# A change to a kernel

A Trainium2 kernel in raw Bass. Each change is traced through the code before it is run; then its result is given, and at the end why.

## The inputs

From the reference program:

~~~python
kernel_name = 'mk_sandwich_d1_jaxref_r8_37dac5'
~~~

The reference program's inputs, by name, type and shape:

~~~text
L0_attn_x: float32 [2, 1024, 128]
L0_attn_gamma_in: float32 [128]
L0_attn_Wq: float32 [128, 1024]
L0_attn_Wk: float32 [128, 1024]
L0_attn_Wv: float32 [128, 1024]
L0_attn_gnn_w: float32 [2, 64, 64]
L0_attn_gnn_b: float32 [2, 64]
L0_attn_lin_w: float32 [64, 64]
L0_attn_lin_b: float32 [64]
L0_attn_Wo: float32 [1024, 128]
L0_attn_gamma_out: float32 [128]
L0_ffn_wqkv: float32 [2, 128, 1536]
L0_ffn_q_scale: float32 [2, 64]
L0_ffn_k_scale: float32 [2, 64]
L0_ffn_wo: float32 [2, 512, 128]
L0_ffn_ln_g: float32 [2, 128]
L0_ffn_ln_b: float32 [2, 128]
L0_ffn_w1: float32 [2, 128, 682]
L0_ffn_b1: float32 [2, 682]
L0_ffn_w2: float32 [2, 341, 128]
L0_ffn_b2: float32 [2, 128]
~~~

## The kernel

This version passes the check below. Parts that the changes do not touch are left out, as marked.

~~~python
from contextlib import ExitStack
import numpy as np
import concourse.bass as bass
from concourse import mybir
F32 = mybir.dt.float32
F32R = mybir.dt.float32r
BF16 = mybir.dt.bfloat16
ACT = mybir.ActivationFunctionType
ALU = mybir.AluOpType
AX = mybir.AxisListType
P = 128
NB, NT, DM = 2, 1024, 128
# ... lines 13 to 39 left out
    def wait_ge(self, sem, value):
        if self.met.get(id(sem), 0) < value:
            self.met[id(sem)] = value
            self.e.wait_ge(sem, value)
# ... lines 44 to 53 left out
def program(nc, I, OUT):
    with ExitStack() as ctx:
# ... lines 56 to 119 left out
        ylin = sb1([P, P])
# ... lines 121 to 231 left out
        a_lin = signal("a_lin", range(1, 5))
# ... lines 233 to 251 left out
        d_vb = signal("d_vb", by_pair)
# ... lines 253 to 260 left out
        d_o1 = signal("d_o1", halves)
# ... lines 262 to 264 left out
        d_lin = signal("d_lin", ["LW", "LB", "ylin"])
# ... lines 266 to 430 left out
            e.dma_start(linb[:], I["L0_attn_lin_b"].rearrange("(d a) -> d a", a=1)).then_inc(ld["lb"], 16)
            e.dma_start(x0[:, 8:16, :], x_tiles[:, 8:16, :]).then_inc(ld["xc"], 16)
            mrow(0)
            for t in range(1, NH):
                if t + 1 < NH:
                    part(t + 1)
                mrow(t)
                if t + 1 < NH:
                    double(t + 1)
                if t == 4:
                    e.dma_start(bandF, I["c_band"].rearrange("s p n -> p s n")).then_inc(ld["band"], 16)
                    e.dma_start(shm, I["c_shift"].rearrange("s p n -> p s n")).then_inc(ld["shm"], 16)
                    e.dma_start(gam_out[:], I["L0_attn_gamma_out"].rearrange("(a d) -> a d", a=1).broadcast_to([P, DM])).then_inc(ld["gout"], 16)
                if t == NH - 3:
                    tables(0)
                if t == NH - 2:
                    weights(0)
            q.wait_ge(*p_sc[NH - 2, NTL - 1])
            e.dma_start(wqkv0, I["L0_ffn_wqkv"][0]).then_inc(ld["wqkv0"], 16)
            for f in fence:
                q.wait_ge(*f[0])
            tables(1)
            e.dma_start(wqkv[1], I["L0_ffn_wqkv"][1]).then_inc(ld["wqkv1"], 16)
            weights(1)
            def values(a):
                l, k, b, kb = of(a)
                q.wait_ge(*a_vv[a])
                q.wait_ge(*p_o[a - 7])
                q.wait_ge(*d_fz["VS"])
                q.wait_ge(*p_o[a - 3])
                e.dma_start(VS[64:P, kb, :], V[0:64, kb, :]).then_inc(s_vs[a % 4], 16)
                if kb < 7:
                    e.dma_start(VS[0:64, kb + 1, :], V[64:P, kb, :]).then_inc(s_vs[a % 4], 16)
            def finish(g):
                l, k0, b, kb = of(4 * g)
                q.wait_ge(*d_res["out", g])
                e.dma_start(OUT[b].rearrange("(k p) d -> p k d", p=P)[:, kb:kb + 4, :], x0[:, k0:k0 + 4, :]).then_inc(s_out, 16)
            values(0)
            values(1)
            for k in range(NA + 1):
                if k + 2 < NA:
                    values(k + 2)
                if k == 26:
                    finish(4)
            finish(5)
            finish(6)
            finish(7)
            e.wait_ge(s_out, 16 * 4)
        def tensor(e):
            q = Queue(e)
            def turn(g, b):
                q.wait_ge(ld["id"], 16)
                q.wait_ge(*(d_ln["in", 4 * g] if g < 2 else w_ln["in", 4 * g + 2]))
                if g >= 2:
                    q.wait_ge(*d_o1[g + 3, 1])
                for r in range(4):
                    m = e.transpose(bank(b)[:, r * P:(r + 1) * P], xn[:, 4 * g + r, :], identF[:])
                m.then_inc(p_turn.up(g), 1)
            def values(g):
                q.wait_ge(ld["wv"], 16)
                for r in range(4):
                    m = e.transpose(bank(6 + g)[:, r * P:(r + 1) * P], Wv[:, (4 * g + r) * P:(4 * g + r + 1) * P], identF[:])
                m.then_inc(p_val.up(("T", g)), 1)
            def mixed(g):
                q.wait_ge(*a_val["T", 1])
                q.wait_ge(ld["w0"], 32)
                for r in range(4):
                    m = e.matmul(bank(6 + g)[:, r * P:(r + 1) * P], WvT[:, (4 * g + r) * P:(4 * g + r + 1) * P], w0d[:],
                                 start=True, stop=True)
                m.then_inc(p_val.up(("W", g)), 1)
            def head0(c):
                q.wait_ge(*d_turn[c])
                q.wait_ge(*w_wd[0])
                sl = slice(c * 512, (c + 1) * 512)
                for i in range(2):
                    b = bank(2 + 2 * i + c)
                    e.matmul(b, twins[:, i, 0, :], xh[:, sl], start=True, stop=False)
                    e.matmul(b, twins[:, i, 1, :], xh[:, sl], start=False, stop=False)
                    m = e.matmul(b, twins[:, i, 0, :], xl[:, sl], start=False, stop=True)
                m.then_inc(p_proj.up((0, c)), 1)
# ... lines 511 to 517 stand in the diff
                    q.wait_ge(ld["wo"], 16)
                    if g == 4:
                        q.wait_ge(*a_lin[3])
                    elif g > 1:
                        q.wait_ge(*a_lin[g - 2])
                    m = e.matmul(bank(b), LW[:], WO[0:DH, 4 * g - 4:4 * g, :], start=True, stop=True)
                else:
                    q.wait_ge(*a_lin[2])
                    for h in range(HA):
                        m = e.matmul(bank(b)[:, 0:P], LBc[:], WO[0:DH, h, :], start=(h == 0), stop=(h == HA - 1))
                m.then_inc(p_lin.up(g), 1)
            def proj(t, c, b):
                if t >= NH:
                    return
                x0_, x1_ = t // HA * NT + c * 512, t // HA * NT + (c + 1) * 512
                q.wait_ge(*d_turn[2 * (t // HA) + c])
                q.wait_ge(*w_wd[t])
                if t == 1:
                    q.wait_ge(*a_q0[c])
                    q.wait_ge(*d_low[0, c])
                else:
                    q.wait_ge(*a_eh[t - 2, 10 + c])
                W = WD[t % RB]
                e.matmul(bank(b), W[:, 0, :], xh[:, x0_:x1_], start=True, stop=False)
                e.matmul(bank(b), W[:, 1, :], xh[:, x0_:x1_], start=False, stop=False)
                e.matmul(bank(b), W[:, 0, :], xl[:, x0_:x1_], start=False, stop=True).then_inc(p_proj.up((t, c)), 1)
            def projv(t, c):
                if t >= NH or t % 2:
                    return
                b = t // HA
                q.wait_ge(*d_turn[2 * b + c])
                q.wait_ge(*w_wr[t])
                if c:
                    q.wait_ge(*d_vb[t + 1, 0])
# ... lines 552 to 558 stand in the diff
                    o = b * NT + (4 * c + k) * P
                    dst = bank(6, 2)[:, k * 2 * P:(k + 1) * 2 * P]
                    e.matmul(dst, xh[:, o:o + P], WR[:, 0, :], start=True, stop=False)
                    e.matmul(dst, xh[:, o:o + P], WR[:, 1, :], start=False, stop=False)
                    m = e.matmul(dst, xl[:, o:o + P], WR[:, 0, :], start=False, stop=True)
                m.then_inc(p_pv.up((t, c)), 1)
            def operands(t):
                if t:
                    q.wait_ge(*twice(t))
                else:
                    q.wait_ge(*d_low[0, 1])
                    q.wait_ge(*a_q0[1])
            def smax(t, k):
                if t >= NH:
                    return
                ib, c = UNITS[k]
                r, b = t % RB, k % 2
                operands(t)
                if k >= 2:
                    q.wait_ge(*d_max[t, k - 2])
                elif t:
                    q.wait_ge(*d_max[t - 1, 10 + k])
                else:
                    q.wait_ge(*d_turn[k])
                lo, hi = c * 512, min((ib + 1) * P, (c + 1) * 512)
                e.matmul(bank(b)[:, 0:hi - lo], Q1[r][:, ib * P:(ib + 1) * P], K1[r][:, lo:hi], start=True,
                         stop=True).then_inc(p_max.up((t, k)), 1)
            def awake(n):
                for _ in range(n):
                    e.matmul(bank(3), xh[:, 0:P], xh[:, 0:512], start=True, stop=True)
            def mrow(t):
                if t >= NH:
                    return
                q.wait_ge(*d_nm[t])
                q.wait_ge(ld["id"], 16)
                q.wait_ge(*(a_rt[t - 1, 1] if t else d_low[1, 0]))
                e.matmul(bank(4)[0:8, 0:P], nm[t % 2][:, 0, :], identF[:], start=True, stop=True).then_inc(p_row.up(t), 1)
            def scores(t, k):
                if t >= NH:
                    return
                r = t % RB
                c, jb, i0, n, o = tiles[k]
                q.wait_ge(*row_ready(t))
                operands(t)
                if k >= 2:
                    q.wait_ge(*a_eh[t, k - 2])
                elif t:
                    q.wait_ge(*(d_low[t + 1, k] if t + 1 < NH else a_eh[t - 1, 10 + k]))
                else:
                    q.wait_ge(*d_low[0, k])
                b = bank(2 + k % 2)
                e.matmul(b[:, 0:n], K1[r][:, jb * P:(jb + 1) * P], Q1[r][:, i0:i0 + n], start=True, stop=False)
                e.matmul(b[:, 0:n], K2[r][:, jb * P:(jb + 1) * P], Q2[r][:, i0:i0 + n], start=False,
                         stop=True).then_inc(p_sc.up((t, k)), 1)
            def av(t, k):
                if t >= NH:
                    return
                r = t % RV
                c, jb, i0, n, o = tiles[k]
                if k == 0:
                    q.wait_ge(*a_row[t])
                if k == 4:
                    q.wait_ge(*a_rt[t, 0])
                q.wait_ge(*d_el[t, k])
                q.wait_ge(*d_vl[t, 1])
                dst = bank(4)[0:66, i0 - c * 512:512]
                e.matmul(dst, VH[r][:, jb, :], Eh[:, o:o + n], start=(jb == 0), stop=False)
                e.matmul(dst, VL[r][:, jb, :], Eh[:, o:o + n], start=False, stop=False)
                m = e.matmul(dst, VH[r][:, jb, :], El[:, o:o + n], start=False, stop=(jb == 4 * c + 3))
                if jb == 4 * c + 3:
                    m.then_inc(p_av.up((t, c)), 1)
            def graph1(t, c):
                if t >= NH:
                    return
                q.wait_ge(*a_rt[t, c])
                q.wait_ge(ld["wg"], 48)
# ... lines 635 to 642 stand in the diff
                    q.wait_ge(*d_y[t - 2, 1])
                for k in range(4):
                    m = e.matmul(bank(6 + k // 2)[:, 130 * (k % 2):130 * (k % 2) + 130], RT[0:66, (4 * c + k) * P:(4 * c + k + 1) * P],
                                 WG[:], start=True, stop=True)
                m.then_inc(p_g1.up((t, c)), 1)
            def graph2(t, k):
                if not 0 <= t < NH:
                    return
                c, jb, i0, n, o = tiles[k]
                q.wait_ge(*d_f2[t, jb // 4])
                if k == 0:
                    q.wait_ge(*(d_p1[t - 1] if t else d_low[1, 1]))
                if k == 4:
                    q.wait_ge(*a_rt2[t, 0])
                dst = bank(5)[:, i0 - c * 512:512]
                e.matmul(dst, F2[:, jb, :], Eh[:, o:o + n], start=(jb == 0), stop=False)
                e.matmul(dst, F2[:, jb, :], El[:, o:o + n], start=False, stop=False).then_inc(p_hop.up((t, k)), 1)
                if jb == 4 * c + 3:
                    q.wait_ge(*d_gl[t, c])
                    for i in range(4):
                        m = e.matmul(bank(5)[:, i * P:(i + 1) * P], G2[:, 4 * c + i, :], identR[:], start=False, stop=(i == 3))
                    m.then_inc(p_hopend.up((t, c)), 1)
            def graph2b(t):
                if not 0 <= t < NH:
                    return
                q.wait_ge(*a_rt2[t, 1])
                q.wait_ge(ld["ww1"], 32)
                for k in range(8):
                    m = e.matmul(bank(5)[:, k * DH:(k + 1) * DH], RT2[:, k * P:(k + 1) * P], WW1[:], start=True, stop=True)
                m.then_inc(p_g2b.up(t), 1)
            def tailT(t, c):
                if t < 0:
                    return
                q.wait_ge(*a_ge2[t])
                q.wait_ge(*d_o1[t, 1])
                q.wait_ge(*(d_o1[t + 1, 1] if t + 1 < NH else d_y[t - 1, c]))
                if t in (4, 5) and c == 0:
                    q.wait_ge(*d_turn[t - 2])
                for k in range(4):
                    m = e.transpose(bank(6 + c)[:, k * P:(k + 1) * P], OF[t % 2][:, 4 * c + k, :], identF[:])
                m.then_inc(p_tT.up((t, c)), 1)
            def tail(t, c):
                if t < 0:
                    return
                q.wait_ge(*a_oft[t, c])
                q.wait_ge(*a_lin[4])
                for k in range(4):
                    m = e.matmul(bank(6 + c)[:, k * P:(k + 1) * P], OFT[:, (4 * c + k) * P:(4 * c + k + 1) * P], WO[:, t % HA, :],
                                 start=True, stop=True)
                m.then_inc(p_y.up((t, c)), 1)
            def xT(g, bk=FB):
                l, k0, b, kb = of(4 * g)
                q.wait_ge(*(d_nm[NH - 1] if g < 2 else fb_before(("xT", g))))
                if l == 0:
                    q.wait_ge(*(d_ln["mid", 2, k0] if b else w_ln["mid", 2, k0 + 2]))
                else:
                    q.wait_ge(*d_dn[g - 4])
                for r in range(4):
                    m = e.transpose(bank(bk)[:, r * P:(r + 1) * P], X[:, k0 + r, :], identF[:])
                m.then_inc(p_xT.up(g), 1)
            def qkv(a):
                l, k, b, kb = of(a)
                q.wait_ge(*a_xT[a // 4 if a else 1])
                q.wait_ge(ld[f"wqkv{l}"], 16)
                q.wait_ge(*(d_rm[a - 1] if a else a_eh[NH - 1, NTL - 2]))
                tok = HT[b][:, kb * P:(kb + 1) * P]
                e.matmul(bank(QB), tok, wqkv[l][:, 0:512], start=True, stop=True)
                e.matmul(bank(KB), tok, wqkv[l][:, 512:1024], start=True, stop=True).then_inc(p_qk.up(a), 1)
                if a >= 4:
                    q.wait_ge(*d_add[a - 4])
                elif a:
                    q.wait_ge(*a_vv[a - 1])
                e.matmul(bank(VB), tok, wqkv[l][:, 1024:1536], start=True, stop=True).then_inc(p_v.up(a), 1)
            turn(0, 0)
            turn(1, 1)
            head0(0)
            head0(1)
            values(0)
            values(1)
            proj(1, 0, 4)
            proj(1, 1, 5)
            smax(0, 0)
            smax(0, 1)
            mixed(0)
            mixed(1)
            smax(0, 2)
            smax(0, 3)
            projv(0, 0)
            awake(10)
            projv(0, 1)
            awake(8)
            for k in range(4, NTL):
                smax(0, k)
                awake(1)
            mrow(0)
            awake(8)
            for t in range(NH + 2):
                if t == NH:
                    xT(0, 0)
                    xT(1, 1)
                scores(t, 0)
                if t in (6, 7):
                    turn(t - 4, 6)
                scores(t, 1)
                graph2(t - 1, 9)
                graph2(t - 1, 6)
                graph2(t - 1, 8)
                smax(t + 1, 0)
# ... lines 751 to 776 stand in the diff
                smax(t + 1, 6)
                av(t, 1)
                graph2(t - 1, 10)
                av(t, 2)
                smax(t + 1, 7)
                av(t, 3)
                scores(t, 9)
                graph2(t - 1, 11)
                smax(t + 1, 8)
                scores(t, 10)
# ... lines 787 to 795 stand in the diff
                proj(t + 2, 0, 2)
                graph1(t, 0)
                graph2b(t - 1)
                if t == NH:
                    qkv(0)
                av(t, 9)
                av(t, 7)
                smax(t + 1, 11)
                proj(t + 2, 1, 3)
                av(t, 8)
                av(t, 10)
                av(t, 11)
                graph2(t, 0)
                smax(t + 1, 10)
                graph2(t, 2)
                graph1(t, 1)
                mrow(t + 1)
                graph2(t, 1)
                graph2(t, 3)
                graph2(t, 4)
                graph2(t, 5)
                graph2(t, 7)
            q.wait_ge(*a_eh[NH - 1, NTL - 1])
            for _ in range(3):
                e.matmul(bank(3), identF[:], WO[:, 0:4, :], start=True, stop=True)
            q.wait_ge(*d_y[NH - 1, 1])
            e.transpose(bank(7)[:, 0:P], identF[:], identF[:]).then_inc(fence[0].up(0), 1)
            for f in fence:
                q.wait_ge(*f[0])
            def qkT(a, i):
                if a >= NA:
                    return
                q.wait_ge(*(d_kn if i else d_rot)[a])
                q.wait_ge(*(a_qk[a, 0] if i else a_qk[a - 1, 1]))
                src = qr[a % 2]
                for c in range(4):
                    m = e.transpose(bank(TB)[:, c * P:(c + 1) * P], src[:, i * 512 + c * P:i * 512 + (c + 1) * P], identF[:])
                m.then_inc(p_tr.up((a, i)), 1)
            def scores2(a):
                if a >= NA:
                    return
                l, k, b, kb = of(a)
                q.wait_ge(*d_band[0])
                q.wait_ge(*a_qk[a, 1])
                q.wait_ge(*d_fz["KT"])
                edge = band[:, 0 if kb else 1, :].unsqueeze(1).broadcast_to([P, 4, P])
                for j in range(2):
                    q.wait_ge(*a_eT[a - 1, j])
                    rows = slice(64 * j, 64 * j + 64)
                    e.matmul(bank(SB + j).rearrange("p (c n) -> p c n", c=4), identB[:], edge, start=True, stop=False)
                    for c in range(4):
                        for w in range(2):
                            m = e.matmul(bank(SB + j)[64 * w:64 * w + 64, c * P:(c + 1) * P], QT[a % 2][rows, c, 64 * w:64 * w + 64],
                                         KT[b][rows, c, kb * P + 64 * w:kb * P + 64 * w + P], start=False, stop=(c == 3))
                    m.then_inc(p_s.up((a, j)), 1)
            def eT(a):
                if a >= NA:
                    return
                for j in range(2):
                    q.wait_ge(*a_ex[a, j])
                    q.wait_ge(*d_en[a, j])
                    for c in range(4):
                        m = e.transpose(bank(SB + j)[:, c * P:(c + 1) * P], E[a % 2][:, 4 * j + c, :], identF[:])
                    m.then_inc(p_te.up((a, j)), 1)
            def av2(a):
                if not 0 <= a < NA:
                    return
                l, k, b, kb = of(a)
                q.wait_ge(*a_oT[a - 1])
                q.wait_ge(*vs_ready(a))
                if kb:
                    q.wait_ge(*vs_ready(a - 1))
                else:
                    q.wait_ge(*d_fz["VS"])
                q.wait_ge(*a_vv[a])
                q.wait_ge(*a_eT[a, 1])
                for c in range(4):
                    for w, v in enumerate((VS, V)):
                        for j in range(2):
                            h = 2 * c + j
# ... lines 876 to 977 left out
        def scalar(e):
# ... lines 979 to 998 left out
            def linear(g, b):
                q.wait_ge(*p_lin[g])
                e.copy(WO[DH:P, 4 * g - 4:4 * g, :], bank(b)[DH:P].rearrange("p (h d) -> p h d", h=4)).then_inc(a_lin.up(g), 1)
# ... lines 1002 to 1044 left out
                q.wait_ge(*(d_sm if jb >= 4 * c else p_sc)[t, k])
                e.activation(Es[:, k % NS, 0:n], b[:, 0:n], ACT.Exp).then_inc(a_es.up((t, k)), 1)
                e.activation(Eh[:, o:o + n], b[:, 0:n], ACT.Exp).then_inc(a_eh.up((t, k)), 1)
            def av(t, c):
                if t >= NH:
                    return
                q.wait_ge(*p_av[t, c])
                q.wait_ge(*p_g1[t - 1, c])
                e.copy(RT[:, c * 512:(c + 1) * 512], bank(4)[0:66, :]).then_inc(a_rt.up((t, c)), 1)
            def feats(t, c):
                if t >= NH:
                    return
                u, ks = t % 2, slice(4 * c, 4 * c + 4)
                q.wait_ge(*d_pre[t, c])
                q.wait_ge(*w_p2[t - 2])
                e.activation(fF[u][:, ks, :], t1[:, ks, :], ACT.Gelu).then_inc(a_ge1.up((t, c)), 1)
                q.wait_ge(*a_ge1[t, c])
                q.wait_ge(*p_hop[t - 1, 11 if c else 6])
                e.copy(F2[:, ks, 0:DH], fF[u][:, ks, :]).then_inc(a_f2.up((t, c)), 1)
            def share(t, c):
                if not 0 <= t < NH:
                    return
                ks = slice(4 * c, 4 * c + 4)
                q.wait_ge(*w_gf[t, c])
                q.wait_ge(*p_hopend[t - 1, c])
                e.copy(G2[:, ks, 0:DH], gf[:, ks, :]).then_inc(a_g2.up((t, c)), 1)
            def hopend(t, c):
                if not 0 <= t < NH:
                    return
                q.wait_ge(*p_hopend[t, c])
                q.wait_ge(*p_g2b[t - 1])
                e.copy(RT2[:, c * 512:(c + 1) * 512], bank(5)).then_inc(a_rt2.up((t, c)), 1)
            def gelu2(t):
                if not 0 <= t < NH:
                    return
                q.wait_ge(*w_p2[t])
                q.wait_ge(*d_o1[t, 1])
                e.activation(OF[t % 2][:, :, DH:P], t3[:], ACT.Gelu).then_inc(a_ge2.up(t), 1)
            def tailT(t, c):
                if t < 0:
                    return
                q.wait_ge(*p_tT[t, c])
                q.wait_ge(*p_y[t - 1, 1])
                e.copy(OFT[:, c * 512:(c + 1) * 512], bank(6 + c)).then_inc(a_oft.up((t, c)), 1)
            def xT(g, bk=FB):
                l, k0, b, kb = of(4 * g)
                q.wait_ge(*p_xT[g])
                if g >= 4:
                    q.wait_ge(*p_v[4 * g - 16 + min(4, 7 - kb)])
                q.wait_ge(*d_fz[f"HT{b}"])
                e.copy(HT[b][0:64, kb * P:kb * P + 512], bank(bk)[0:64, :])
                e.copy(HT[b][64:P, kb * P + 1:kb * P + 513], bank(bk)[64:P, :]).then_inc(a_xT.up(g), 1)
            def square(a):
                q.wait_ge(*p_qk[a])
                q.wait_ge(*d_ss[a - 1])
                e.activation(sq, bank(QB, 2), ACT.Square).then_inc(a_sq.up(a), 1)
            q.wait_ge(*w_half[0])
            e.activation(fsc[:, 0:1], half[:, 0:1], ACT.Exp)
            turn(0)
            turn(1)
            head0(0)
            head0(1)
            values(0)
            values(1)
            proj(1, 0, 4)
            proj(1, 1, 5)
            mixed(0)
            mixed(1)
            projv(0, 0)
            projv(0, 1)
            mrow(0)
            for t in range(NH + 2):
                exp_table(t)
                if t == NH:
                    xT(0, 0)
                    xT(1, 1)
                scores(t, 0)
                if t in (6, 7):
                    turn(t - 4)
                scores(t, 1)
# ... lines 1125 to 1149 stand in the diff
                scores(t, 11)
                gelu_table(t)
                feats(t, 0)
                proj(t + 2, 1, 3)
                av(t, 1)
                share(t, 0)
                gelu2(t - 1)
                if t == NH:
                    square(0)
                mrow(t + 1)
                hopend(t, 0)
                feats(t, 1)
            e.copy(fsc[:, 0:1], identF[:, 0:1]).then_inc(fence[2].up(0), 1)
            for f in fence:
                q.wait_ge(*f[0])
            def values2(a):
                l, k, b, kb = of(a)
                q.wait_ge(*p_v[a])
                q.wait_ge(*p_o[a - 8])
                if a >= 8:
                    q.wait_ge(*vs_ready(a - 8))
                e.copy(V[:, kb, :], bank(VB)).then_inc(a_vv.up(a), 1)
            def qkT(a, i):
                if a >= NA:
                    return
                l, k, b, kb = of(a)
                q.wait_ge(*p_tr[a, i])
                q.wait_ge(*(p_s[a - 15, 1] if i else p_s[a - 2, 1]))
                dst = KT[b][:, :, DH + kb * P:DH + (kb + 1) * P] if i else QT[a % 2]
                e.copy(dst, bank(TB).rearrange("p (c n) -> p c n", c=4)).then_inc(a_qk.up((a, i)), 1)
            def exps(a):
                if a >= NA:
                    return
                u, w = a % 2, a % 3
                for j in range(2):
                    q.wait_ge(*d_mn[a, j])
                    q.wait_ge(*p_te[a - 2, 1])
                    q.wait_ge(*d_en[a - 2, 1])
                    for c in range(4):
                        n = 4 * j + c
                        m = e.activation(E[u][:, n, :], bank(SB + j)[:, c * P:(c + 1) * P], ACT.Exp, bias=nmx[u][:, n:n + 1],
                                         scale=sc8[w][:, n:n + 1], accum_out=Z[u][:, n:n + 1])
                    m.then_inc(a_ex.up((a, j)), 1)
            def eT(a):
                if a >= NA:
                    return
                for j in range(2):
                    q.wait_ge(*p_te[a, j])
                    q.wait_ge(*p_o[a - 2])
                    e.copy(ET[a % 2][:, 4 * j:4 * j + 4, :],
                           bank(SB + j).rearrange("p (c n) -> p c n", c=4)).then_inc(a_eT.up((a, j)), 1)
            def outT(a):
                if not 0 <= a < NA:
                    return
                q.wait_ge(*p_o[a])
                q.wait_ge(*p_wo[a - 1])
                e.copy(OT, bank(OB)).then_inc(a_oT.up(a), 1)
            def shift(g, b=FB):
                q.wait_ge(*p_sh[g])
                q.wait_ge(*p_hT[g - 1])
                e.copy(H[:, :, 64:P], bank(b)[:, 0:256].rearrange("p (r d) -> p r d", r=4)).then_inc(a_sh.up(g), 1)
            def hT(g):
                l = g // 4
                q.wait_ge(*p_hT[g])
                q.wait_ge(*p_up[g - 1, 2])
                q.wait_ge(ld[f"w{l}_"], 192)
                e.activation(HF, bank(FB), ACT.Identity, bias=lnp[l][:, 1:2], scale=lnp[l][:, 0:1]).then_inc(a_hf.up(g), 1)
            def gate(g, c, b=FB):
                l, n = g // 4, CH[c][1]
                q.wait_ge(*p_gate[g, c])
                q.wait_ge(*d_up[g - 1, 2])
                e.activation(GP[0:n, c, :], bank(b)[0:n, :], ACT.Identity, bias=b1[l][0:n, 3 + c:4 + c]).then_inc(a_gate.up((g, c)), 1)
            def gelu(g):
                n = CH[2][1]
                q.wait_ge(*a_gate[g, 2])
                e.activation(GP[:, 0:2, :], GP[:, 0:2, :], ACT.Gelu)
                e.activation(GP[0:n, 2, :], GP[0:n, 2, :], ACT.Gelu).then_inc(a_ge.up(g), 1)
            values2(0)
            square(1)
            values2(1)
# ... lines 1230 to 1416 left out
        def vector(e):
# ... lines 1418 to 1441 left out
            def linear(g, b):
                q.wait_ge(*p_lin[g])
                if g == 0:
                    q.wait_ge(ld["lb"], 16)
                    q.wait_ge(*d_zero["lw"])
                    e.tensor_copy(LW[:, DH:P], bank(b)[0:DH, 0:DH]).then_inc(d_lin.up("LW"), 1)
                    e.tensor_copy(LBc[:], linb[:].broadcast_to([DH, P])).then_inc(d_lin.up("LB"), 1)
                else:
                    e.tensor_copy(ylin[:], bank(b)[:, 0:P]).then_inc(d_lin.up("ylin"), 1)
                    q.wait_ge(*d_lin["ylin"])
                    began(0)
            def began(b):
                q.wait_ge(*d_turn[2 * b + 1])
                e.tensor_copy(Y[:, 8 * b:8 * b + 8, :], ylin[:].unsqueeze(1).broadcast_to([P, 8, P])).then_inc(d_began.up(b), 1)
# ... lines 1456 to 1470 left out
            def projv(t, c):
# ... lines 1472 to 1477 left out
                for i in range(2):
# ... lines 1479 to 1481 left out
                    e.tensor_tensor(vB[r][:, ks, :], pv[:, :, i, 0:DH], gb[:, 0:1, :].broadcast_to([P, 4, DH]), ALU.add).then_inc(d_vb.up((u, c)), 1)
# ... lines 1483 to 1521 left out
            def graph1(t, c):
# ... lines 1523 to 1548 left out
                e.tensor_tensor(four(t1[:, ks, :]), four(t1[:, ks, :]), pv[:, :, :, DH:P], ALU.add).then_inc(d_o1.up((t, c)), 1)
                q.wait_ge(*d_o1[t, c])
# ... lines 1551 to 1554 left out
                q.wait_ge(*d_vb[t, c])
# ... lines 1556 to 1601 left out
                elif s == 1:
                    q.wait_ge(*d_ln[key])
                    e.tensor_tensor(x0[:, k0:z, :], x0[:, k0:z, :], Y[:, k0:z, :], ALU.add).then_inc(d_res.up(("mid", k0)), 1)
            def squares(a):
                w = a % 3
                q.wait_ge(*a_sq[a])
                q.wait_ge(*d_sc8[a - 3])
                e.tensor_reduce(ss[w], sq.rearrange("p (s d) -> p s d", d=DH), AX.X, ALU.add).then_inc(d_ss.up(a), 1)
                q.wait_ge(*d_ss[a])
                e.tensor_scalar(ss[w], ss[w], 1e-24, None, ALU.max).then_inc(d_s2.up(a), 1)
            def rotate(a):
                l, k, b, kb = of(a)
                u = a % 2
                pv = bank(QB, 2).rearrange("p (s h d) -> p s h d", s=2, d=DH)
                r4 = qr[u].rearrange("p (s h d) -> p s h d", s=2, d=DH)
                t4 = tm.rearrange("p (s h d) -> p s h d", s=2, d=DH)
                q.wait_ge(*a_sq[a])
                q.wait_ge(*w_tab[l])
                q.wait_ge(*p_tr[a - 2, 1])
                q.wait_ge(*d_rot[a - 1])
                e.tensor_tensor(r4, pv, tabl[l][:, 0, kb, :, :].unsqueeze(2).broadcast_to([P, 2, 8, DH]), ALU.mult)
                for hf in range(2):
                    m = e.tensor_tensor(t4[:, :, :, 32 * hf:32 * hf + 32], pv[:, :, :, 32 - 32 * hf:64 - 32 * hf],
                                        tabl[l][:, 1, kb, :, 32 * hf:32 * hf + 32].unsqueeze(2).broadcast_to([P, 2, 8, 32]), ALU.mult)
                m.then_inc(d_rm.up(a), 1)
                q.wait_ge(*d_rm[a])
                e.tensor_tensor(qr[u], qr[u], tm, ALU.add).then_inc(d_rot.up(a), 1)
            gammas = {}
            e.memset(w0d[:], 0.0).then_inc(d_zero.up("w0d"), 1)
            e.memset(WG[:], 0.0).then_inc(d_zero.up("WG"), 1)
            e.memset(masks[:, 0:3, :], 0.0).then_inc(d_zero.up("cm"), 1)
            e.memset(ini[:, 0, :], 0.0)
            e.memset(ini[:, 1, :], 1.0).then_inc(own.up(), 1)
            q.wait_ge(*own.now())
            for i in range(RV):
                e.tensor_copy(VL[i][:, :, 64:66], ini[:, 0:1, 0:2].broadcast_to([P, 8, 2]))
                e.tensor_copy(VH[i][:, :, 64:66], ini[:, 1:2, 0:2].broadcast_to([P, 8, 2]))
            for i in range(RB):
                e.tensor_copy(K2[i][64:65, :], ini[64:65, 1, 0:1].broadcast_to([1, NT]))
            e.memset(qsc[0:64, :], 1.0)
            e.memset(qsc[64:P, :], 0.125).then_inc(d_zero.up("ini"), 1)
            e.memset(LW[:], 0.0).then_inc(d_zero.up("lw"), 1)
            q.wait_ge(*ld_x[0])
            ln_stats(("in", 0), x0, 0, 4, True)
            q.wait_ge(*ld_x[1])
            ln_stats(("in", 4), x0, 4, 8, True)
            ln_apply(("in", 0), xn, x0, 0, 4)
            ln_apply(("in", 4), xn, x0, 4, 8)
            turn(0, 0)
            turn(1, 1)
            head0(0)
            head0(1)
            q.wait_ge(ld["id"], 16)
            e.tensor_copy(identR[:], identF[:]).then_inc(d_ident.up("R"), 1)
            e.tensor_copy(identB[:], identF[:]).then_inc(d_ident.up("B"), 1)
            for c in range(2):
                lower(1, c, 4 + c)
            for k in range(4):
                smax(0, k)
            for c in range(2):
                projv(0, c)
            for k in range(4, NTL):
                smax(0, k)
            for t in range(NH + 2):
                if t == NH:
                    q.wait_ge(*p_proj[NH - 1, 1])
                    q.wait_ge(*p_pv[NH - 2, 1])
                    e.memset(HT[0][64:P, 0:1], 0.0).then_inc(d_fz.up("HT0"), 1)
                    q.wait_ge(ld["band"], 16)
                    e.tensor_copy(band[:], bandF).then_inc(d_band.up(0), 1)
                if t == NH + 1:
                    squares(0)
                    rotate(0)
                acausal(t, 0)
                acausal(t, 1)
                scores(t, 0)
                if t in (6, 7):
                    turn(t - 4, 6)
                if t == 8:
                    began(1)
# ... lines 1682 to 1688 stand in the diff
                scores(t, 2)
                smax(t + 1, 2)
                scores(t, 3)
                smax(t + 1, 3)
                scores(t, 4)
                smax(t + 1, 4)
# ... lines 1695 to 1700 stand in the diff
                if 18 <= t < 30:
                    onward_stats(2 * ((t - 18) % 4), (t - 18) // 4, 2)
                acausal(t, 8)
                scores(t, 5)
                smax(t + 1, 6)
                share(t - 1, 1)
                scores(t, 6)
                projv(t + 1, 0)
                scores(t, 7)
                acausal(t, 9)
                acausal(t, 10)
                smax(t + 1, 7)
# ... lines 1713 to 1720 stand in the diff
                smax(t + 1, 9)
                graph1(t, 0)
                scores(t, 11)
                lower(t + 2, 0, 2)
                feats(t, 0)
                graph2b(t - 1)
                smax(t + 1, 11)
                lower(t + 2, 1, 3)
                smax(t + 1, 10)
                share(t, 0)
                graph1(t, 1)
                feats(t, 1)
            e.tensor_copy(fsc[:, 2:3], identF[:, 0:1]).then_inc(fence[1].up(0), 1)
            for f in fence:
                q.wait_ge(*f[0])
            def norms(a):
                if a >= NA:
                    return
                u, w = a % 2, a % 3
                kr = qr[u][:, 512:1024].rearrange("p (h d) -> p h d", d=DH)
                q.wait_ge(*w_pw[a])
                q.wait_ge(*d_rot[a])
                q.wait_ge(*a_ex[a - 3, 1])
                e.tensor_tensor(kr, kr, ss[w][:, 8:16].unsqueeze(2).broadcast_to([P, 8, DH]), ALU.mult).then_inc(d_kn.up(a), 1)
                e.tensor_scalar(sc8[w].rearrange("p (j c) -> p c j", j=2), ss[w][:, 0:8].rearrange("p (c j) -> p c j", j=2),
                                8.0, None, ALU.mult).then_inc(d_sc8.up(a), 1)
            def softmax(a):
                if a >= NA:
                    return
                u, w = a % 2, a % 3
                for j in range(2):
                    n4 = slice(4 * j, 4 * j + 4)
                    q.wait_ge(*p_s[a, j])
                    q.wait_ge(*a_ex[a - 2, 1])
                    e.tensor_reduce(nmx[u][:, n4], bank(SB + j).rearrange("p (c n) -> p c n", c=4), AX.X, ALU.max,
                                    negate=True).then_inc(own.up(), 1)
                    q.wait_ge(*own.now())
                    q.wait_ge(*d_sc8[a])
                    e.tensor_tensor(nmx[u][:, n4], nmx[u][:, n4], sc8[w][:, n4], ALU.mult).then_inc(d_mn.up((a, j)), 1)
            def normalise(a):
                if a >= NA:
                    return
                u = a % 2
                for j in range(2):
                    n4 = slice(4 * j, 4 * j + 4)
                    q.wait_ge(*a_ex[a, j])
                    e.reciprocal(rZ[u][:, n4], Z[u][:, n4]).then_inc(own.up(), 1)
                    q.wait_ge(*own.now())
                    e.tensor_tensor(E[u][:, n4, :], E[u][:, n4, :], rZ[u][:, n4].unsqueeze(2).broadcast_to([P, 4, P]),
                                    ALU.mult).then_inc(d_en.up((a, j)), 1)
            def add(a):
                if not 0 <= a < NA:
                    return
                l, k, b, kb = of(a)
                q.wait_ge(*p_wo[a])
                q.wait_ge(*p_xT[a // 4])
                if l:
                    q.wait_ge(*d_dn[a // 4 - 4])
                e.tensor_tensor(X[:, k, :], X[:, k, :], bank(VB)[:, 0:P], ALU.add).then_inc(d_add.up(a), 1)
            def norm(g):
                q.wait_ge(*a_sh[g])
                q.wait_ge(*w_sh[g])
                ln_stats(("h", g), H, 0, 4)
                ln_apply(("h", g), H, H, 0, 4)
            def up(g, c, b=FB):
                l, n = g // 4, CH[c][1]
                q.wait_ge(*p_up[g, c])
                q.wait_ge(*a_ge[g])
                q.wait_ge(*p_dn[g - 1])
                q.wait_ge(*d_fz["PT"])
                q.wait_ge(ld[f"w{l}_"], 192)
                e.scalar_tensor_tensor(PT[0:n, c, :], bank(b)[0:n, :], b1[l][0:n, c:c + 1], GP[0:n, c, :],
                                       ALU.add, ALU.mult).then_inc(d_up.up((g, c)), 1)
            def down(g, b=FB):
                k0 = of(4 * g)[1]
                q.wait_ge(*p_dn[g])
                q.wait_ge(*p_sh[min(g + 1, NG - 1)])
                q.wait_ge(*d_add[4 * g + 3])
                e.tensor_tensor(X[:, k0:k0 + 4, :], X[:, k0:k0 + 4, :], bank(b).rearrange("p (r d) -> p r d", r=4),
                                ALU.add).then_inc(d_dn.up(g), 1)
# ... lines 1801 to 1895 left out
~~~

## The check

Each version is built for the chip and then run in the instruction-level simulator with its race detector on. The run must end, and the outputs must be finite and agree with the reference within bounds. A version can fail by a data race, a semaphore race, a deadlock, NaN or inf, wrong values, a read of memory that it has not written, or a refusal by the build. The simulator fills memory that was never written with NaN and refuses most reads of bytes that still belong to an earlier tile.

## Change 1, to the kernel above

~~~diff
--- before.py
+++ after.py
@@ -511,7 +511,7 @@
             def linear(g, b):
                 if g == 0:
                     q.wait_ge(ld["lw"], 16)
-                    q.wait_ge(*d_vb[1, 1])
+                    q.wait_ge(*d_o1[0, 1])
                     m = e.transpose(bank(b)[0:DH, 0:DH], linw[:], identF[0:DH, 0:DH])
                 elif g < 5:
                     q.wait_ge(*d_lin["LB"])
@@ -552,7 +552,8 @@
                 elif t == 0:
                     q.wait_ge(*a_val["W", 1])
                 elif t == 2:
-                    q.wait_ge(*d_o1[0, 1])
+                    q.wait_ge(*a_lin[4])
+                    q.wait_ge(*d_lin["ylin"])
                 else:
                     q.wait_ge(*d_y[t - 3, 1])
                 for k in range(4):
@@ -635,8 +636,7 @@
                 if c:
                     q.wait_ge(*d_o1[t, 0])
                 elif t == 0:
-                    q.wait_ge(*d_lin["ylin"])
-                    q.wait_ge(*a_lin[4])
+                    q.wait_ge(*d_vb[1, 1])
                 elif t % 2 and t + 2 < NH:
                     q.wait_ge(*d_vb[t + 2, 1])
                 else:
@@ -751,26 +751,29 @@
                 smax(t + 1, 1)
                 scores(t, 2)
                 tailT(t - 2, 0)
-                if t == 0:
+                if t == 1:
                     linear(0, 7)
                 scores(t, 3)
                 tailT(t - 2, 1)
                 smax(t + 1, 2)
-                if t == 0:
+                if t == 1:
                     linear(1, 6)
                 av(t, 0)
                 scores(t, 4)
                 smax(t + 1, 3)
-                if t == 0:
+                if t == 1:
                     linear(2, 7)
                 scores(t, 5)
                 tail(t - 2, 0)
                 smax(t + 1, 4)
-                if t == 0:
+                if t == 1:
                     linear(3, 6)
                 scores(t, 6)
                 tail(t - 2, 1)
                 smax(t + 1, 5)
+                if t == 1:
+                    linear(4, 6)
+                    linear(5, 7)
                 scores(t, 7)
                 scores(t, 8)
                 projv(t + 1, 0)
@@ -787,9 +790,6 @@
                 projv(t + 1, 1)
                 av(t, 4)
                 av(t, 5)
-                if t == 0:
-                    linear(4, 6)
-                    linear(5, 7)
                 scores(t, 11)
                 smax(t + 1, 9)
                 av(t, 6)
@@ -1125,25 +1125,25 @@
                 tailT(t - 2, 0)
                 scores(t, 2)
                 scores(t, 3)
-                if t == 0:
+                if t == 1:
                     linear(1, 6)
                 tailT(t - 2, 1)
                 scores(t, 4)
-                if t == 0:
+                if t == 1:
                     linear(2, 7)
                 scores(t, 5)
                 scores(t, 6)
                 share(t - 1, 1)
-                if t == 0:
+                if t == 1:
                     linear(3, 6)
                 scores(t, 7)
+                if t == 1:
+                    linear(4, 6)
                 projv(t + 1, 0)
                 scores(t, 8)
                 av(t, 0)
                 scores(t, 9)
                 scores(t, 10)
-                if t == 0:
-                    linear(4, 6)
                 projv(t + 1, 1)
                 hopend(t - 1, 1)
                 proj(t + 2, 0, 2)
@@ -1682,7 +1682,7 @@
                 smax(t + 1, 0)
                 acausal(t, 2)
                 smax(t + 1, 1)
-                if t == 0:
+                if t == 1:
                     linear(0, 7)
                 acausal(t, 3)
                 scores(t, 1)
@@ -1695,6 +1695,8 @@
                 tail(t - 2, 0)
                 tail(t - 2, 1)
                 smax(t + 1, 5)
+                if t == 1:
+                    linear(5, 7)
                 if 2 <= t < 6:
                     q.wait_ge(*ld_x[(4 + 2 * t) // 4])
                     ln_stats(("in", 4 + 2 * t), x0, 4 + 2 * t, 6 + 2 * t, True)
@@ -1713,8 +1715,6 @@
                 scores(t, 8)
                 smax(t + 1, 8)
                 scores(t, 9)
-                if t == 0:
-                    linear(5, 7)
                 projv(t + 1, 1)
                 scores(t, 10)
                 acausal(t, 11)
~~~

### Trace

1. Diff, in order.
- PE `linear(0)` waits `d_o1[0, 1]` instead of `d_vb[1, 1]` (bank 7).
- PE `projv(2, 0)` waits `a_lin[4]` and `d_lin["ylin"]` instead of `d_o1[0, 1]` (banks 6 and 7).
- PE `graph1(0, 0)` waits `d_vb[1, 1]` instead of `ylin` and `a_lin[4]` (banks 6 and 7).
- PE `linear(0..3)` moves from t=0 to t=1. `linear(4, 6)` and `linear(5, 7)` move to t=1, after `smax(t + 1, 5)`; the old calls go.
- ScalarE `linear(1..4)` moves to t=1, with 4 now after `scores(t, 7)`.
- VectorE `linear(0, 7)` moves to t=1; `linear(5, 7)` goes to t=1, after `smax(t + 1, 5)`.
- No buffer, shape or operand changes.

2. Banks 6 and 7 in PE order. Before the loop, `projv(0, 1)` writes `bank(6, 2)`. At t=0 the next user is now `graph1(0, 0)`, whose wait is `d_vb[1, 1]`. Is that the last read of the projv data? VectorE handles both heads in `for i in range(2)`, and its add from `pv` increments `d_vb.up((u, c))`, so the i=1, c=1 increment follows the i=0 reads on the in-order engine. The left-out ScalarE `projv` might also read PSUM. The PE code overwrites the same banks from c=0 to c=1 under `q.wait_ge(*d_vb[t + 1, 0])` alone, and odd heads use `d_vb[t + 2, 1]` before graph1. The guard is therefore the one that this dataflow uses for this hand-over.

3. `graph1(0, 1)` waits `d_o1[0, 0]`. At t=1, `linear(0, 7)` waits `d_o1[0, 1]`, incremented by the VectorE add that reads `pv[:, :, :, DH:P]`. Does bank 6 need its own guard in `linear(1, 6)`? It waits `d_lin["LB"]`, which follows `linear(0)` and so `d_o1[0, 1]`. Covered. PE users between them: `tailT(-1, ·)` returns at t<0, `turn` into bank 6 runs only at t=6 and 7, and `graph2`, `mrow`, `smax` and `scores` use banks 5, 4, 0/1 and 2/3.

4. Reuse inside the linear group.
- `linear(2, 7)` after `linear(0, 7)`: the `LW` copy reads bank 7, and `LB`, counted after `LW`, is waited for.
- `linear(3, 6)` waits `a_lin[1]`.
- `linear(4, 6)` waits `a_lin[3]`.
- `linear(5, 7)` waits `a_lin[2]`.
- `linear(2)` names `a_lin[0]`, outside `range(1, 5)`, but that line and call existed and built; absent keys appear throughout, as in `p_o[a - 7]`.

All reuses are ordered.

5. `projv(2, 0)` at t=1 writes both banks. Outstanding readers are ScalarE on bank 6 (`a_lin[4]`) and VectorE on bank 7 (`ylin`); both are waited. The dropped `d_o1[0, 1]` was already waited for by the same queue at `linear(0)`. Then `graph1(1, 0)` waits `d_vb[3, 1]`, as before.

6. Could the earlier `d_o1[0, 1]` wait hang? PE issues `graph1(0, 1)` in t=0, before any t=1 work. VectorE reaches `graph1(0, 1)` after `smax(1, 11)`, `lower(2, 1)`, `smax(1, 10)` and `share(0, 0)`; the PE producers `smax(1, 11)`, `proj(2, 1)` and `smax(1, 10)` all precede PE's t=1 work. ScalarE supplies `a_rt[0, 1]` and `share(0, 0)` in its t=0 trip. No cycle through a t=1 instruction appears.

7. Start of t=1. PE: `scores(1, 0)`, `scores(1, 1)`, `graph2(0, 9)`, `(0, 6)`, `(0, 8)`, `smax(2, 0)`, `smax(2, 1)`, `scores(1, 2)`, `linear(0)`. The graph2 calls need `d_f2[0, ·]`, from `feats(0, 1)` at the latest. VectorE: `acausal(1, 0)`, `acausal(1, 1)`, `scores(1, 0)`, `smax(2, 0)`, `acausal(1, 2)`, `smax(2, 1)`, `linear(0)`. All their PE producers come before PE's `linear(0)`. `scores(1, 2)` on PE needs `a_eh[1, 0]`, for which `acausal(1, 0)` suffices. That part advances.

8. ScalarE then does `scores(1, 2)`, `scores(1, 3)`, `linear(1)`. PE issues `scores(1, 3)`, `smax(2, 2)`, `linear(1)`, then `av(1, 0)`, `scores(1, 4)`. `scores(1, 4)` needs only `a_eh[1, 2]`; `av(1, 0)` needs `d_el[1, 0]`, issued before VectorE's `linear(0)`. ScalarE `scores(1, 4)` then `linear(2)`; PE has `scores(1, 4)`, `smax(2, 3)`, `linear(2)`. Matched.

9. The tight place: VectorE's `linear(5, 7)` stands before `acausal(1, 8)`, `scores(1, 5)` and `share(0, 1)`. It needs PE `linear(5)`, behind PE `linear(4)`, which needs `a_lin[3]`. ScalarE gives that after `scores(1, 5)`, `scores(1, 6)` and its own `share(0, 1)`. Do these need later VectorE work?
- Tiles 5 and 6 are not acausal (VectorE masks 0–3 and 8–11), so they wait `p_sc`.
- Their `Es` slots need an earlier `d_el`; VectorE has passed `scores(1, 4)`. `NS` is left out; two slots would suffice.
- PE `scores(1, 6)` needs `a_eh[1, 4]`.
- ScalarE `share(0, 1)` waits `w_gf[0, 1]` and `p_hopend[-1, 1]`. The `w_gf` producer is left out. ScalarE's `share` writes the first part of `G2`; VectorE's `share`, whose body is left out, cannot be shown to feed it.

No cycle is shown by printed lines.

10. PE before `linear(4)`: `smax(2, 4)` needs `d_max[2, 2]` and `smax(2, 5)` needs `d_max[2, 3]`; VectorE issues `smax(2, 2)` and `smax(2, 3)` before `linear(5)`. VectorE's `smax(2, 5)` precedes `linear(5, 7)`, and PE's `smax(2, 5)` precedes PE `linear(4)`. ScalarE's `linear(4)` follows `scores(1, 7)`, which needs PE `scores(1, 7)`, after `linear(5)` but behind no wait on `a_lin[4]`. PE `projv(2, 0)` comes after `scores(1, 8)`, which needs `a_eh[1, 6]`. ScalarE's `projv(2, 0)` follows `linear(4)`. That is acyclic.

11. First uses of the later data. `began(0)` writes `Y[:, 0:8]` in VectorE's t=1; `tail(-1, ·)` sits above it, and the first real `tail(0, 0)` is at t=2. `began(1)` reads `ylin` at t=8. `WO[DH:P]` is first read by PE `tail(0, 0)` at t=2, under `q.wait_ge(*a_lin[4])`. The `linear` matmuls read only `WO[0:DH]`, disjoint from ScalarE's writes. `ylin` is its own `sb1` tile; the allocations of `LW` and `LBc` are left out.

12. Weighing. Arithmetic is unchanged, so values should hold. The riskiest new access is `graph1(0, 0)` writing banks 6 and 7 ahead of the linear group, closed by `q.wait_ge(*d_vb[1, 1])`, with `q.wait_ge(*d_o1[0, 1])` closing the hand-over back. The residual risk is a hang through the unseen `w_gf` or `NS`. A pass is forecast.

Verdict before the run: it passes the check (chance of passing: 87 in 100).

### Result

The version passed the check. It also gave the right result on a Trainium2 chip.

## Why change 1 passed

A near version deadlocked:

~~~text
DeadlockException: Deadlock detected!
simulate(): machine quiescent with 46 timeline(s) still parked — deadlock:
  core 0 I-10515: parked on SemWait { wait: SyncWait { sync_type: semaphore, id: 105, ant_name: Some("p_max"), wait_mode: sem_ge_imm, wait_value: Some(31), wait_reg: None }, receive_overhead_ns: 7 }
  core 0 I-105: parked on SemWait { wait: SyncWait { sync_type: semaphore, id: 118, ant_name: Some("a_hi"), wait_mode: sem_ge_imm, wait_value: Some(5), wait_reg: None }, receive_overhead_ns: 0 }
[cut]
~~~

From that version to this one:

~~~diff
--- before.py
+++ after.py
@@ -1696,4 +1696,6 @@
                 tail(t - 2, 1)
                 smax(t + 1, 5)
+                if t == 1:
+                    linear(5, 7)
                 if 2 <= t < 6:
                     q.wait_ge(*ld_x[(4 + 2 * t) // 4])
@@ -1706,6 +1708,4 @@
                 share(t - 1, 1)
                 scores(t, 6)
-                if t == 1:
-                    linear(5, 7)
                 projv(t + 1, 0)
                 scores(t, 7)
~~~

The fragile spot is the new PE wait in `projv(2, 0)`, `q.wait_ge(*d_lin["ylin"])`. On the PE queue `projv(t + 1, 0)` stands before `smax(t + 1, 6)`. VectorE increments `ylin` in `linear(5, 7)`, so at t=1 that call must precede VectorE's `smax(2, 6)`, which needs the PE matmul of that unit. Here it does, directly after `smax(t + 1, 5)`, whose PE twin comes before PE's `linear(5, 7)`.

The near version put `linear(5, 7)` after `scores(t, 6)`, hence behind `smax(t + 1, 6)`. VectorE then waits for PE's `smax(2, 6)`, behind `projv(2, 0)`, which waits for `ylin`, which VectorE has not reached. The message fits: with 12 units per head, `p_max` at 31 is 12 + 12 + 7, the seventh unit of head 2, `smax(2, 6)`. The message does not name the PE partner; likely it is `projv(2, 0)`. The cut list's `a_hi` line is not tied to printed code.

At t=0 the old place was harmless: PE's wait on `ylin` then stood in `graph1(0, 0)`, and the last unit before VectorE's `linear(5, 7)` was `smax(1, 8)`, whose PE twin comes before that wait. The rule comes from the code: in-order queues must not each wait on something behind the other's wait.

The bank hand-overs hold through `d_vb[1, 1]`, `d_o1[0, 1]`, `a_lin[4]` and `ylin`.

The trace in hindsight. The forecast was right. Steps 5, 9 and 10 decided it, but partly: step 5 names the `ylin` wait and step 10 puts VectorE's `smax(2, 5)` before `linear(5, 7)`. No step asks whether `smax(2, 6)` could stand between them, the cycle the near version hit.

Step 8, "`scores(1, 4)` needs only `a_eh[1, 2]`": false; `scores` also waits `row_ready(t)` and calls `operands(t)`. Both were already waited for at `scores(1, 0)`, so the order stands.

Step 2 rested partly on the left-out ScalarE `projv`, step 9 on the left-out `w_gf`, `share` and `NS`. The simulator pass, with its race detector on, settles those doubts for the simulator; the chip result was stated separately.

To carry over. When a block of work moves to another loop trip and a new wait on its result is added, check on each in-order queue that the producer comes before any instruction whose partner sits behind that wait. Here the old wait on `ylin`, in `graph1(0, 0)`, stood late enough in PE's trip that the question did not arise.
